# A change to a kernel

A Trainium2 kernel in Tile. Each change is traced through the code before it is run; then its result is given, and at the end why.

## The inputs

From the reference program:

~~~python
kernel_name = 'mk_adj_resnorm_d2_adj_512_8be6e3'
def setup_inputs(seed: int = 0):
    np.random.seed(seed)
    _w = jnp.asarray
    def _rec_inputs():
        import jax
        import jax.numpy as jnp
        _gk = jax.random.key(seed)
        x = -0.001547 + 1.001 * jax.random.normal(jax.random.fold_in(_gk, 1), (128, 128, 512), jnp.float32)
        _w = (1.0 + jnp.arange(128, dtype=jnp.float32)) ** -0.5
        _w = _w / _w.mean()
        _pij = jnp.clip(0.125 * _w[:, None] * _w[None, :], 0.0, 1.0)
        _a = jax.random.uniform(jax.random.fold_in(_gk, 2), (128, 128)) < _pij
        _a = jnp.logical_or(_a, jnp.swapaxes(_a, -1, -2))
        _a = jnp.logical_or(_a, jnp.eye(128, dtype=bool))
        _af = _a.astype(jnp.float32)
        _af = _af * jax.random.uniform(jax.random.fold_in(_gk, 3), (128, 128), jnp.float32, 0.05, 0.237401)
        adj = _af
        return x, adj
    x, adj = _rec_inputs()
    def _L0_gnn_setup():
        import jax, jax.numpy as jnp
        import numpy as np
        key = jax.random.key(seed)
        k1, k2, k3, k4 = jax.random.split(key, 4)
        B, D, N = (4, 128, 512)
        scale = 1.0 / np.sqrt(2 * D)
        x = jax.random.normal(k1, (B, D, N), dtype=jnp.float32)
        W1 = jax.random.normal(k2, (D, D), dtype=jnp.float32) * scale
        W2 = jax.random.normal(k3, (D, D), dtype=jnp.float32) * scale
        b = jax.random.normal(k4, (D,), dtype=jnp.float32) * scale
        return {'x': x, 'W1': W1, 'W2': W2, 'b': b}
    _L0_gnn_all = _L0_gnn_setup()
    _L0_gnn_in = {k: v for k, v in _L0_gnn_all.items() if k in ('b', )}
    del _L0_gnn_all
    def _L1_gnn_setup():
        import jax, jax.numpy as jnp
        import numpy as np
        B, N, D, H = (16, 1025, 512, 8)
        LN_EPS = 1e-05
        def _make_mask(key, n):
            n_proto = n - 1
            adj = jax.random.bernoulli(key, 0.03, (n_proto, n_proto)).astype(jnp.float32)
            adj = jnp.clip(adj + adj.T + jnp.eye(n_proto, dtype=jnp.float32), 0.0, 1.0)
            mask = jnp.zeros((n, n), dtype=jnp.float32)
            mask = mask.at[0, :].set(1.0).at[:, 0].set(1.0)
            mask = mask.at[1:, 1:].set(adj)
            return mask
        key = jax.random.key(seed)
        ks = jax.random.split(key, 7)
        s = 1.0 / np.sqrt(D)
        return {'x': jax.random.normal(ks[0], (B, N, D), dtype=jnp.float32), 'w_qkv': jax.random.uniform(ks[1], (D, 3 * D), dtype=jnp.float32, minval=-s, maxval=s), 'w_proj': jax.random.uniform(ks[2], (D, D), dtype=jnp.float32, minval=-s, maxval=s), 'b_proj': jnp.zeros((D,), dtype=jnp.float32), 'ln_gamma': jnp.ones((D,), dtype=jnp.float32), 'ln_beta': jnp.zeros((D,), dtype=jnp.float32), 'attn_mask': _make_mask(ks[3], N)}
    _L1_gnn_all = _L1_gnn_setup()
    _L1_gnn_in = {k: v for k, v in _L1_gnn_all.items() if k in ('w_qkv', 'w_proj', 'b_proj', 'ln_gamma', 'ln_beta', )}
    del _L1_gnn_all
    return {
        "x": x,
        "adj": adj,
        "L0_gnn_b": _L0_gnn_in["b"],
        "L1_gnn_w_qkv": _L1_gnn_in["w_qkv"],
        "L1_gnn_w_proj": _L1_gnn_in["w_proj"],
        "L1_gnn_b_proj": _L1_gnn_in["b_proj"],
        "L1_gnn_ln_gamma": _L1_gnn_in["ln_gamma"],
        "L1_gnn_ln_beta": _L1_gnn_in["ln_beta"],
    }
~~~

## The kernel

This version passes the check below.

~~~python
from contextlib import ExitStack
import concourse.bass as bass
import concourse.tile as tile
from concourse import mybir
from concourse.bass import ds, ts
from concourse.masks import make_identity
from concourse._compat import with_exitstack
F32 = mybir.dt.float32
AF = mybir.ActivationFunctionType
ALU = mybir.AluOpType
AX = mybir.AxisListType
@with_exitstack
def kernel_body(
    ctx: ExitStack,
    tc: tile.TileContext,
    x: bass.AP,
    adj: bass.AP,
    l0_b: bass.AP,
    w_qkv: bass.AP,
    w_proj: bass.AP,
    b_proj: bass.AP,
    ln_gamma: bass.AP,
    ln_beta: bass.AP,
    out: bass.AP,
):
    nc = tc.nc
    B, P, D = x.shape
    H = 8
    HD = D // H
    KC = D // P
    G = 4
    GT = G * P
    HT = GT // 2
    HE = D // 2
    NG = B // G
    NP = H // 2
    Q = 4
    QS = P // Q
    LA = 10
    EPS = 1e-5
    SCALE = HD ** -0.5
    const = ctx.enter_context(tc.tile_pool(name="const", bufs=1))
    sb = ctx.enter_context(tc.tile_pool(name="sb", bufs=1))
    small = ctx.enter_context(tc.tile_pool(name="small", bufs=4))
    dram = ctx.enter_context(tc.tile_pool(name="dram", bufs=3, space=bass.MemoryType.DRAM))
    psum = ctx.enter_context(tc.tile_pool(name="psum", bufs=1, space=bass.MemoryType.PSUM))
    pin = tc.keep_in_program_order
    def pe(*args, **kwargs):
        pin(nc.tensor.matmul(*args, **kwargs))
    def tt(eng, dst, a, b, op):
        pin(eng.tensor_tensor(dst, a, b, op))
    adj_sb = const.tile([P, P], F32, name="adj_sb")
    pin(nc.sync.dma_start(out=adj_sb, in_=adj))
    bias0 = const.tile([P, 1], F32, name="bias0")
    pin(nc.sync.dma_start(out=bias0, in_=l0_b.unsqueeze(1)))
    def broadcast(queue, name, src):
        t = const.tile([P, D], F32, name=name)
        pin(queue.dma_start(out=t, in_=src.partition_broadcast(P)))
        return t
    xs, pairs = {}, {}
    def load(q, *queues):
        tag, bufs = ("o", 3) if 2 <= q <= 4 else ("x", 2)
        pairs[q] = t = sb.tile([P, 2, D], F32, tag=tag, name=f"x_{q}", bufs=bufs)
        for j, queue in enumerate(queues):
            pin(queue.dma_start(out=t[:, j], in_=x[2 * q + j]))
        if not queues:
            pin(nc.sync.dma_start(out=t, in_=x[ds(2 * q, 2)].rearrange("j p d -> p j d")))
        for j in range(2):
            xs[2 * q + j] = t[:, j]
    def weight_load(w, src, col1, col2, cols, width):
        rows = src.rearrange("(d c p) e -> d p c e", d=2, p=P)
        for i, d, col in ((0, 0, col1), (3, 0, col2), (1, 1, col1), (2, 1, col2)):
            pin(
                nc.sync.dma_start(
                    out=w[:, i, :, ds(cols, width)], in_=rows[d, :, :, ds(col + cols, width)]
                )
            )
    def weight_sums(w, cols, width):
        t = w[:, :, :, ds(cols, width)]
        b11, b21, b22, b12 = (t[:, i] for i in range(4))
        tt(nc.gpsimd, t[:, 4], b12, b11, ALU.subtract)
        tt(nc.gpsimd, t[:, 6], b22, b12, ALU.subtract)
        tt(nc.gpsimd, t[:, 5], b22, t[:, 4], ALU.subtract)
        tt(nc.gpsimd, t[:, 3], b21, t[:, 5], ALU.subtract)
    WQK = [P, 7, 2, D]
    wqk = sb.tile(WQK, F32, tag="wqk", name="wqk")
    wv = const.tile([P, 7, 2, HE], F32, name="wv")
    wp = const.tile([P, 7, 2, HE], F32, name="wp")
    for q in range(2):
        load(q, nc.scalar, nc.sync)
    be_bc = broadcast(nc.scalar, "be_bc", ln_beta)
    weight_load(wqk, w_qkv, 0, D, 0, HE)
    load(2)
    weight_load(wqk, w_qkv, 0, D, HE, HE)
    load(3)
    ident = const.tile([P, P], F32, name="ident")
    make_identity(nc, ident)
    mhalf = const.tile([P, 1], F32, name="mhalf")
    pin(nc.gpsimd.memset(mhalf, -0.5))
    ones = const.tile([1, P], F32, name="ones")
    pin(nc.gpsimd.memset(ones, 1.0))
    adjT = const.tile([P, P], F32, name="adjT")
    pt0 = psum.tile([P, P], F32, tag="po", name="pt0")
    pin(nc.tensor.transpose(pt0, adj_sb, ident))
    pin(nc.vector.tensor_copy(adjT, pt0))
    mask = const.tile([P, P], F32, name="mask")
    pin(nc.vector.tensor_scalar(mask, adj_sb, 0.0, -3.0e38, ALU.is_equal, ALU.mult))
    class Unit:
        def __init__(self, name, lefts, mm, out):
            self.name, self.lefts, self.mm, self.out = name, lefts, mm, out
            self.banks, self.snaps = {}, {}
        def product(self, i):
            bank, first = {1: (1, True), 6: (1, False), 7: (1, False), 2: (2, True),
                           5: (3, True), 3: (3, False), 4: (4, True)}[i]
            if first:
                self.banks[bank] = psum.tile(
                    [P, 2, HT], F32, tag=f"b{bank}", name=f"b{bank}_{self.name}"
                )
            self.mm(self.banks[bank], i - 1, self.lefts[i], first)
        def snap(self, k):
            t = sb.tile([P, 2, HT], F32, tag=f"u{k}", name=f"u{k}_{self.name}")
            pin(nc.scalar.copy(t, self.banks[1]))
            self.snaps[k] = t
        def result(self, half, col):
            bank, k = {(0, 0): (2, 1), (0, 1): (3, 2), (1, 0): (4, 3), (1, 1): (3, 3)}[half, col]
            pin(
                nc.vector.tensor_tensor(
                    self.out[half, col], self.banks[bank], self.snaps[k], ALU.add
                )
            )
    def left_sums(name, a11, a12, a21, a22):
        s = [
            sb.tile([P, 2, HT], F32, tag=f"{name[0]}s{k}", name=f"s{k}_{name}") for k in range(1, 5)
        ]
        return dict(zip((1, 2, 3, 4, 5, 6, 7), (a11, a12, s[3], a22, s[0], s[1], s[2]))), (
            (s[0], a21, a22, ALU.add),
            (s[1], s[0], a11, ALU.subtract),
            (s[2], a11, a21, ALU.subtract),
            (s[3], a12, s[1], ALU.subtract),
        )
    def run_sums(sums, eng=None):
        for dst, a, b, op in sums:
            tt(eng or nc.gpsimd, dst, a, b, op)
    def weight_stationary(w, cols):
        def mm(bank, i, left, first):
            for k in range(2):
                for c in range(2):
                    pe(
                        bank[:, k],
                        lhsT=w[:, i, c, ds(cols + k * P, P)],
                        rhs=left[:, c],
                        start=first and k == 0 and c == 0,
                        stop=True,
                        skip_group_check=True,
                    )
        return mm
    def tokens_stationary(w):
        def mm(bank, i, left, first):
            for k in range(2):
                for c in range(2):
                    pe(
                        bank[:, k],
                        lhsT=left[:, c, ts(k, P)],
                        rhs=w[:, i, c],
                        start=first and k == 0 and c == 0,
                        stop=True,
                        skip_group_check=True,
                    )
        return mm
    NC = 6
    stat_of = {}
    def bn(src, mv, k):
        st = small.tile([P, 6], F32, tag="st", name=f"st_{k}_{mv.name}")
        pin(nc.vector.bn_stats(st, src))
        pin(nc.vector.bn_aggr(mv[:, k], st))
    def finish_stats(mv, keys):
        n = len(keys)
        if n == 0:
            return
        sh = small.tile([P, NC], F32, tag="sh", name=f"sh_{mv.name}")
        pin(nc.vector.tensor_scalar(sh[:, :n], mv[:, :n, 0], -1.0, None, ALU.mult))
        rs = small.tile([P, NC], F32, tag="rs", name=f"rs_{mv.name}")
        pin(nc.gpsimd.tensor_scalar(rs[:, :n], mv[:, :n, 1], EPS, None, ALU.add))
        tt(nc.gpsimd, rs[:, :n], rs[:, :n], mhalf.to_broadcast([P, n]), ALU.pow)
        tt(nc.gpsimd, sh[:, :n], sh[:, :n], rs[:, :n], ALU.mult)
        for k, key in enumerate(keys):
            stat_of[key] = rs[:, k : k + 1], sh[:, k : k + 1]
    def normalize(dst, src, key):
        rs, sh = stat_of.pop(key)
        pin(nc.scalar.activation(dst, src, AF.Identity, bias=sh, scale=rs))
    pas, rr, xts, x1T, spill = {}, {}, {}, {}, {}
    def l0_mm(f, tag="pa"):
        pas[f] = psum.tile([P, D], F32, tag=tag, name=f"pa_{f}")
        pe(pas[f], lhsT=adjT, rhs=xs[f], start=True, stop=True)
    def l0_max(f):
        amax = small.tile([P, 1], F32, tag="amax", name=f"amax_{f}")
        pin(nc.vector.tensor_reduce(amax, pas.pop(f), AX.X, ALU.max))
        rr[f] = small.tile([P, 1], F32, tag="r", name=f"r_{f}")
        pin(nc.vector.tensor_scalar(rr[f], amax, bias0, 0.0, ALU.add, ALU.max))
    def l0_add(f):
        pin(nc.scalar.activation(xs[f], xs[f], AF.Identity, bias=rr.pop(f)))
    def l0_norm(f):
        normalize(xs[f], xs[f], ("y", f))
    def x1T_tile(g):
        if g not in x1T:
            x1T[g] = sb.tile([P, 2, KC, 2, Q, QS], F32, tag="x1T", name=f"x1T_{g}", bufs=2)
        return x1T[g]
    def l0_transpose(q):
        xts[q] = sb.tile([P, Q, KC, 2, QS], F32, tag="xt", name=f"xt_{q}", bufs=2)
        for j in range(2):
            pin(
                nc.vector.transpose(
                    xts[q][:, :, :, j].rearrange("p q c b -> p c q b"),
                    xs[2 * q + j].rearrange("p (c q a) -> p c q a", c=KC, q=Q),
                )
            )
    def l0_transpose_pe(f):
        g, h, j = place(f)
        ps = psum.tile([P, KC, P], F32, tag=f"pss{j % 2}", name=f"pt_{f}")
        for c in range(KC):
            pin(nc.tensor.transpose(ps[:, c], xs[f][:, ts(c, P)], ident))
        pin(
            nc.vector.tensor_copy(x1T_tile(g)[:, h, :, j].rearrange("p c i b -> p c (i b)"), ps)
        )
    def l0_move(q, parts):
        g, h = divmod(q, 2)
        t = x1T_tile(g)[:, h].rearrange("p c j i b -> p (c j) i b")
        for k in parts:
            i, r = divmod(k, Q)
            pin(
                nc.sync.dma_start(
                    out=t[ds(r * QS, QS), :, i],
                    in_=xts[q][ds(i * QS, QS), r].rearrange("p c j b -> p (c j) b"),
                )
            )
    def l0_beta(q):
        t = pairs[q]
        tt(nc.gpsimd, t, t, be_bc.unsqueeze(1).to_broadcast([P, 2, D]), ALU.add)
    def l0_spill(q):
        spill[q] = dram.tile([P, 2, D], F32, tag="spill", name=f"spill_{q}", bufs=14)
        pin(nc.sync.dma_start(out=spill[q], in_=pairs.pop(q)))
    x_lefts, qk, vs = {}, {}, {}
    def x_sums(g):
        t = x1T[g].rearrange("p h c j i b -> p h c (j i b)")
        blocks = [t[:, h, ds(2 * d, 2)] for h in range(2) for d in range(2)]
        x_lefts[g], sums = left_sums(f"x_{g}", *blocks)
        return sums
    def qk_unit(g, q):
        for h in range(2):
            qk[g, q, h] = sb.tile(
                [P, 2, 2, HT], F32, tag=f"qk{h}", name=f"qk_{g}_{q}_{h}", bufs=2 + h
            )
        out = {(h, c): qk[g, q, h][:, c] for h in range(2) for c in range(2)}
        return Unit(f"qk_{g}_{q}", x_lefts[g], weight_stationary(wqk, 2 * q * P), out)
    def v_unit(g):
        for h in range(2):
            vs[g, h] = sb.tile([P, 2, D], F32, tag="v", name=f"v_{g}_{h}", bufs=2)
        out = {(h, c): vs[g, h][:, :, ds(c * HE, HE)] for h in range(2) for c in range(2)}
        return Unit(f"v_{g}", x_lefts.pop(g), tokens_stationary(wv), out)
    pss, prob, psums, pT, pos, oT = {}, {}, {}, {}, {}, {}
    nmax = {}
    def place(b):
        g, j = divmod(b, G)
        return g, j // 2, j % 2
    def scores(b, banks=("pss0", "pss1")):
        g, h, jj = place(b)
        pss[b] = [
            psum.tile([P, NP, P], F32, tag=tag, name=f"pss{par}_{b}")
            for par, tag in enumerate(banks)
        ]
        for pr in range(NP):
            for par in range(2):
                t = qk[g, pr // 2, h][ds(par * HD, HD), :, pr % 2, ts(jj, P)]
                pe(pss[b][par][:, pr], lhsT=t[:, 0], rhs=t[:, 1], start=True, stop=True)
    def softmax_max(b):
        s = sb.tile([P, 2, NP, P], F32, tag="s", name=f"s_{b}", bufs=2)
        for par in range(2):
            pin(
                nc.vector.scalar_tensor_tensor(
                    s[:, par],
                    pss[b][par],
                    SCALE,
                    mask.unsqueeze(1).to_broadcast([P, NP, P]),
                    ALU.mult,
                    ALU.add,
                )
            )
        del pss[b]
        prob[b] = s.rearrange("p a h m -> p (a h) m")
        nmax[b] = small.tile([P, H], F32, tag="nmax", name=f"nmax_{b}")
        pin(nc.vector.tensor_reduce(nmax[b], prob[b], AX.X, ALU.max, negate=True))
    def softmax_exp(b, heads=range(H)):
        if 0 in heads:
            psums[b] = small.tile([P, H], F32, tag="sums", name=f"sums_{b}")
        for i in heads:
            pin(
                nc.scalar.activation(
                    prob[b][:, i],
                    prob[b][:, i],
                    AF.Exp,
                    bias=nmax[b][:, i : i + 1],
                    accum_out=psums[b][:, i : i + 1],
                )
            )
    def softmax_div(b):
        rec = small.tile([P, H], F32, tag="rec", name=f"rec_{b}")
        pin(nc.vector.reciprocal(rec, psums.pop(b)))
        p = prob[b]
        tt(nc.vector, p, p, rec.unsqueeze(2).to_broadcast([P, H, P]), ALU.mult)
    us, hops = {}, {}
    def prob_transpose(b):
        us[b] = u = sb.tile([P, Q, H, QS], F32, tag="pu", name=f"pu_{b}", bufs=2)
        pin(
            nc.vector.transpose(
                u.rearrange("p q h b -> p h q b"),
                prob.pop(b).rearrange("p h (q a) -> p h q a", q=Q),
            )
        )
    def prob_write(b):
        hops[b] = dram.tile([Q, QS, Q, H * QS], F32, tag="hop", name=f"hop_{b}")
        pin(
            nc.sync.dma_start(
                out=hops[b].rearrange("i a q f -> (i a) (q f)"),
                in_=us.pop(b).rearrange("p q h b -> p (q h b)"),
            )
        )
    def prob_read(b):
        hop = hops.pop(b)
        pT[b] = sb.tile([P, Q, H, QS], F32, tag="pT", name=f"pT_{b}", bufs=2)
        for q in range(Q):
            pin(
                nc.sync.dma_start(
                    out=pT[b][ds(q * QS, QS)].rearrange("a i h b -> a i (h b)"),
                    in_=hop[:, :, q].rearrange("i a f -> a i f"),
                )
            )
    def prob_move(b):
        prob_transpose(b)
        prob_write(b)
        prob_read(b)
    def attend(b, tag="po"):
        g, h, jj = place(b)
        v, t = vs[g, h], pT.pop(b)
        pos[b] = psum.tile([P, NP, P], F32, tag=tag, name=f"po_{b}")
        for pr in range(NP):
            for par in range(2):
                pe(
                    pos[b][ds(par * HD, HD), pr],
                    lhsT=v[:, jj, ds((2 * pr + par) * HD, HD)],
                    rhs=t[:, :, par * NP + pr],
                    start=True,
                    stop=True,
                )
    def attend_copy(b):
        g, h, jj = place(b)
        if jj == 0:
            oT[g, h] = sb.tile([P, KC, HT], F32, tag="oT", name=f"oT_{g}_{h}", bufs=2)
        pin(nc.scalar.copy(oT[g, h][:, :, ts(jj, P)], pos.pop(b)))
    o_lefts, os_ = {}, {}
    def o_sums(g):
        blocks = [oT[g, h][:, ds(2 * d, 2)] for h in range(2) for d in range(2)]
        o_lefts[g], sums = left_sums(f"o_{g}", *blocks)
        return sums
    def o_unit(g):
        for h in range(2):
            os_[g, h] = sb.tile([P, 2, D], F32, tag="o", name=f"o_{g}_{h}", bufs=3)
        out = {(h, c): os_[g, h][:, :, ds(c * HE, HE)] for h in range(2) for c in range(2)}
        return Unit(f"o_{g}", o_lefts[g], tokens_stationary(wp), out)
    def last_load():
        t = sb.tile(WQK, F32, tag="wqk", name="wlast")
        w = t[:, :2].rearrange("p a b e -> p (a b) e")
        pin(nc.sync.dma_start(out=w, in_=w_proj.rearrange("(c p) e -> p c e", p=P)))
        return w, t[:, 2:].rearrange("p a b e -> p (a b) e")
    def add_bias(dst, cols):
        pe(dst, lhsT=ones, rhs=bp_bc[0:1, cols], start=False, stop=True, skip_group_check=True)
    def last_project(b, w, tag):
        g, h, jj = place(b)
        ps = psum.tile([P, D], F32, tag=tag, name=f"pp_{b}")
        for c in range(KC):
            pe(
                ps,
                lhsT=oT[g, h][:, c, ts(jj, P)],
                rhs=w[:, c],
                start=c == 0,
                stop=True,
                skip_group_check=True,
            )
        add_bias(ps, slice(0, D))
        os_[b] = ps
    zs, xr = {}, {}
    def o_of(b):
        g, h, jj = place(b)
        return os_[b] if b in os_ else os_[g, h][:, jj]
    def tail_bias(q):
        g, h = divmod(q, 2)
        t = os_[g, h]
        tt(nc.gpsimd, t, t, bp_bc.unsqueeze(1).to_broadcast([P, 2, D]), ALU.add)
    def tail_reload(q):
        xr[q] = sb.tile([P, 2, D], F32, tag="xr", name=f"xr_{q}", bufs=2)
        pin(nc.sync.dma_start(out=xr[q], in_=spill.pop(q)))
        for j in range(2):
            rs_[2 * q + j] = xr[q][:, j]
    def tail_reload_one(b, place):
        rs_[b] = place
        pin(nc.sync.dma_start(out=place, in_=spill[b // 2][:, b % 2]))
    rs_, zp = {}, {}
    def tail_inner(q):
        zp[q] = sb.tile([P, 2, D], F32, tag="z", name=f"z_{q}")
        for j in range(2):
            b = 2 * q + j
            normalize(zp[q][:, j], o_of(b), ("o", b))
            zs[b] = rs_[b]
    def tail_residual(q):
        z, r, (g, h) = zp.pop(q), xr.pop(q), divmod(q, 2)
        rs_pair[q] = r
        tt(nc.gpsimd, z, z, ga_bc.unsqueeze(1).to_broadcast([P, 2, D]), ALU.mult)
        tt(nc.gpsimd, z, z, os_[g, h], ALU.add)
        tt(nc.gpsimd, r, r, z, ALU.add)
    def tail_outer(q):
        for b in (2 * q, 2 * q + 1):
            normalize(zs[b], zs[b], ("z", b))
    def tail_store(q):
        pair = rs_pair.pop(q)
        pin(nc.sync.dma_start(out=out[ds(2 * q, 2)].rearrange("j p d -> p j d"), in_=pair))
    rs_pair, ends = {}, {}
    class Rows:
        def __getitem__(self, b):
            return o_of(b)
    o_rows = Rows()
    def z_tile(b):
        q, j = divmod(b, 2)
        tag, bufs = {58: ("x", 2), 59: ("x", 2), 60: ("z", 1), 61: ("xt", 2)}.get(q, ("xs", 1))
        if tag == "xs":
            zs[b] = sb.tile([P, D], F32, tag=f"xs{b - B + G + 1}", name=f"z_{b}")
            return
        if q not in ends:
            ends[q] = sb.tile([P, 2, D], F32, tag=tag, name=f"zl_{q}", bufs=bufs)
        zs[b] = ends[q][:, j]
    def tail_inner_one(b):
        z_tile(b)
        normalize(zs[b], o_of(b), ("o", b))
    def tail_residual_one(b):
        tt(nc.gpsimd, zs[b], zs[b], ga_bc, ALU.mult)
        tt(nc.gpsimd, zs[b], zs[b], o_of(b), ALU.add)
        tt(nc.gpsimd, zs[b], zs[b], rs_.pop(b), ALU.add)
    def tail_fused(b, mean):
        z_tile(b)
        z, o, (rs, _) = zs[b], o_of(b), stat_of.pop(("o", b))
        stt = nc.vector.scalar_tensor_tensor
        pin(stt(z, o, mean, ga_bc, ALU.subtract, ALU.mult))
        pin(stt(z, z, rs, o, ALU.mult, ALU.add))
        tt(nc.vector, z, z, rs_.pop(b), ALU.add)
    def tail_outer_one(b):
        z = zs.pop(b)
        normalize(z, z, ("z", b))
        pin(nc.sync.dma_start(out=out[b], in_=z))
    def stats(name, *items):
        mv = small.tile([P, NC, 2], F32, tag="mv", name=f"mv_{name}")
        for k, (kind, b) in enumerate(items):
            bn({"o": o_of, "z": zs.get, "y": xs.get}[kind](b), mv, k)
        finish_stats(mv, items)
        return mv
    for f, tag in enumerate(("pa", "po", "b3", "b4")):
        l0_mm(f, tag)
    mv = [small.tile([P, NC, 2], F32, tag="mv", name=f"mv_first_{k}") for k in range(2)]
    for f in range(G):
        l0_max(f)
        l0_add(f)
        if f > 0:
            bn(xs[f - 1], mv[(f - 1) // 2], (f - 1) % 2)
        if f == 2:
            finish_stats(mv[0], [("y", 0), ("y", 1)])
    bn(xs[3], mv[1], 1)
    finish_stats(mv[1], [("y", 2), ("y", 3)])
    weight_sums(wqk, 0, HE)
    weight_sums(wqk, HE, HE)
    for f in range(G):
        l0_norm(f)
    for f in range(G):
        l0_transpose_pe(f)
    sums = x_sums(0)
    cur = qk_unit(0, 0)
    load(4)
    weight_load(wv, w_qkv, 2 * D, 2 * D + HE, 0, HE)
    cur.product(1)
    cur.snap(1)
    cur.product(2)
    run_sums(sums, nc.vector)
    for q in range(2):
        l0_beta(q)
        l0_spill(q)
    cur.result(0, 0)
    cur.product(6)
    cur.snap(2)
    cur.product(5)
    for f, tag in zip(range(G, 2 * G), ("pa", "po", "pss0", "pss1")):
        l0_mm(f, tag)
    for f in range(G, 2 * G):
        l0_max(f)
        l0_add(f)
    cur.product(4)
    cur.product(7)
    stats("second", *(("y", f) for f in range(G, 2 * G)))
    before = cur
    cur = qk_unit(0, 1)
    load(5)
    weight_load(wp, w_proj, 0, HE, 0, HE)
    ga_bc = broadcast(nc.sync, "ga_bc", ln_gamma)
    bp_bc = broadcast(nc.sync, "bp_bc", b_proj)
    weight_sums(wv, 0, HE)
    before.snap(3)
    before.result(1, 1)
    before.result(1, 0)
    for f in range(G, G + 2):
        l0_norm(f)
    cur.product(1)
    cur.snap(1)
    cur.product(2)
    cur.result(0, 0)
    before.product(3)
    before.result(0, 1)
    for f in range(G + 2, 2 * G):
        l0_norm(f)
    cur.product(6)
    cur.snap(2)
    cur.product(5)
    for q in range(2, 4):
        l0_transpose(q)
    for q in range(2, 4):
        l0_beta(q)
        l0_move(q, range(Q * Q))
    for f, tag in ((8, "pa"), (9, "po")):
        l0_mm(f, tag)
        l0_max(f)
        l0_add(f)
    for q in range(2, 4):
        l0_spill(q)
    cur.product(4)
    cur.product(7)
    stats("third", ("y", 8), ("y", 9))
    before = cur
    def tails(p):
        return [q if q >= 0 else None for q in (p - 3, p - 4, p - 5)]
    for p in range(B // 2 - 3):
        g, ph = divmod(p, 2)
        a, b = 2 * p, 2 * p + 1
        first = v_unit(0) if p == 0 else qk_unit(g + 1, ph)
        n = p + 4 if p + 4 < B // 2 else None
        f = p + 5 if p + 5 < B // 2 else None
        ta, tb, to = tails(p)
        mv = small.tile([P, NC, 2], F32, tag="mv", name=f"mv_{p}")
        keys = []
        def one(kind, src, q):
            for t in (2 * q, 2 * q + 1):
                bn(src[t], mv, len(keys))
                keys.append((kind, t))
        if p > 0:
            attend(a - 2)
            before.snap(3)
            attend_copy(a - 2)
            attend(b - 2, "pa")
            attend_copy(b - 2)
            scores(a)
            scores(b, ("po", "pa"))
        else:
            before.snap(3)
        before.result(1, 1)
        if ph == 0 and p > 0:
            run_sums(xsums[2:3])
        if ph == 0 and ta is not None:
            tail_bias(ta)
        if ph == 0 and g > 0:
            run_sums(o_sums(g - 1))
        if n is not None:
            for j in range(2):
                l0_norm(2 * n + j)
        if tb is not None:
            tail_inner(tb)
            tail_residual(tb)
        if p > 0:
            softmax_max(a)
        before.result(1, 0)
        if p > 0:
            softmax_max(b)
        first.product(1)
        first.snap(1)
        first.product(2)
        if p > 0:
            softmax_exp(a)
        first.result(0, 0)
        before.product(3)
        before.result(0, 1)
        if p == 0:
            scores(a)
            scores(b, ("po", "pa"))
            softmax_max(a)
            softmax_max(b)
            softmax_exp(a)
        if ph == 0 and p > 0:
            run_sums(xsums[3:])
        if n is not None:
            l0_transpose(n)
            l0_move(n, range(8))
            l0_beta(n)
        if ph == 1 and ta is not None:
            tail_bias(ta)
        first.product(6)
        softmax_exp(b, range(4))
        first.snap(2)
        softmax_exp(b, range(4, H))
        first.product(5)
        first.product(4)
        first.product(7)
        softmax_div(a)
        prob_transpose(a)
        prob_write(a)
        if n is not None:
            l0_move(n, range(8, 11))
        prob_read(a)
        if ph == 1 and tb is not None:
            one("z", zs, tb)
        if ph == 0 and ta is not None:
            one("o", o_rows, ta)
        first.snap(3)
        softmax_div(b)
        prob_transpose(b)
        prob_write(b)
        if n is not None:
            l0_move(n, range(11, 14))
        prob_read(b)
        first.result(1, 1)
        first.result(1, 0)
        if f is not None:
            for j in range(2):
                l0_mm(2 * f + j, f"pss{j}")
        if to is not None:
            tail_outer(to)
            tail_store(to)
        if n is not None:
            l0_move(n, range(14, 16))
            l0_spill(n)
        if ta is not None:
            tail_reload(ta)
        if p + 6 < B // 2:
            load(p + 6)
        if p == 0:
            weight_sums(wp, 0, HE)
            xsums = x_sums(1)
            run_sums(xsums[:3])
            second = qk_unit(1, 0)
        else:
            second = v_unit(g + 1) if ph else o_unit(g - 1)
        second.product(1)
        second.snap(1)
        second.product(2)
        if f is not None:
            for j in range(2):
                l0_max(2 * f + j)
                l0_add(2 * f + j)
        if ph == 0 and tb is not None:
            one("z", zs, tb)
        if ph == 1 and ta is not None:
            one("o", o_rows, ta)
        first.product(3)
        first.result(0, 1)
        second.product(6)
        second.snap(2)
        second.product(5)
        second.result(0, 0)
        second.product(4)
        second.product(7)
        if p == 0:
            run_sums(xsums[3:])
        if f is not None:
            one("y", xs, f)
        finish_stats(mv, keys)
        if ph == 1 and g + 2 < NG:
            xsums = x_sums(g + 2)
            run_sums(xsums[:2])
        before = second
    L = B - 1
    p = B // 2 - 3
    a, b = 2 * p, 2 * p + 1
    first = qk_unit(NG - 1, 1)
    attend(a - 2)
    before.snap(3)
    attend_copy(a - 2)
    attend(b - 2, "pa")
    attend_copy(b - 2)
    scores(a)
    scores(b, ("po", "pa"))
    before.result(1, 1)
    tail_inner(p - 4)
    tail_residual(p - 4)
    softmax_max(a)
    before.result(1, 0)
    softmax_max(b)
    first.product(1)
    first.snap(1)
    first.product(2)
    softmax_exp(a)
    first.result(0, 0)
    before.product(3)
    before.result(0, 1)
    first.product(6)
    softmax_exp(b, range(4))
    first.snap(2)
    softmax_exp(b, range(4, H))
    first.product(5)
    first.product(4)
    first.product(7)
    for q in (p - 3, p - 2):
        tail_bias(q)
    softmax_div(a)
    prob_move(a)
    mv = small.tile([P, NC, 2], F32, tag="mv", name="mv_last")
    bn(zs[2 * p - 8], mv, 0)
    bn(zs[2 * p - 7], mv, 1)
    first.snap(3)
    softmax_div(b)
    prob_move(b)
    first.result(1, 1)
    first.result(1, 0)
    tail_outer(p - 5)
    tail_store(p - 5)
    tail_reload(p - 3)
    second = v_unit(NG - 1)
    second.product(1)
    second.snap(1)
    second.product(2)
    for k in range(4):
        bn(o_of(2 * p - 6 + k), mv, 2 + k)
    finish_stats(mv, [("z", 2 * p - 8), ("z", 2 * p - 7)] + [("o", 2 * p - 6 + k) for k in range(4)])
    first.product(3)
    first.result(0, 1)
    scores(L - 3)
    softmax_max(L - 3)
    second.product(6)
    second.snap(2)
    second.product(5)
    softmax_exp(L - 3)
    second.result(0, 0)
    second.product(4)
    second.product(7)
    wlast, room = last_load()
    for t in (L - 9, L - 8):
        tail_reload_one(t, room[:, t - L + 9])
    before = second
    attend(L - 5)
    before.snap(3)
    attend_copy(L - 5)
    attend(L - 4, "pa")
    attend_copy(L - 4)
    sums = o_sums(NG - 2)
    cur = o_unit(NG - 2)
    scores(L - 2)
    before.result(1, 1)
    run_sums(sums)
    tail_outer(p - 4)
    for t in (L - 11, L - 10):
        tail_inner_one(t)
        tail_residual_one(t)
    softmax_max(L - 2)
    before.result(1, 0)
    cur.product(1)
    cur.snap(1)
    cur.product(2)
    for k in range(2):
        add_bias(cur.banks[2][:, k], slice(0, HE))
    before.product(3)
    for t in (L - 9, L - 8):
        tail_inner_one(t)
    softmax_div(L - 3)
    prob_move(L - 3)
    softmax_exp(L - 2)
    tail_store(p - 4)
    for t in range(L - 7, L + 1):
        tail_reload_one(t, room[:, t - L + 9])
    cur.result(0, 0)
    before.result(0, 1)
    scores(L - 1)
    cur.product(4)
    for k in range(2):
        add_bias(cur.banks[4][:, k], slice(0, HE))
    cur.product(6)
    cur.snap(2)
    cur.product(5)
    for k in range(2):
        add_bias(cur.banks[3][:, k], slice(HE, D))
    cur.product(7)
    for t in (L - 9, L - 8):
        tail_residual_one(t)
    softmax_div(L - 2)
    prob_move(L - 2)
    softmax_max(L - 1)
    attend(L - 3)
    attend_copy(L - 3)
    last_project(L - 3, wlast, "b2")
    scores(L)
    mv = small.tile([P, NC, 2], F32, tag="mv", name="mv_last_1")
    bn(zs[L - 11], mv, 0)
    softmax_max(L)
    softmax_exp(L - 1)
    bn(zs[L - 10], mv, 1)
    finish_stats(mv, [("z", L - 11), ("z", L - 10)])
    cur.snap(3)
    attend(L - 2, "pa")
    attend_copy(L - 2)
    last_project(L - 2, wlast, "b1")
    softmax_exp(L)
    softmax_div(L - 1)
    prob_move(L - 1)
    cur.result(1, 1)
    cur.result(1, 0)
    cur.product(3)
    stats("last_2", ("o", L - 5), ("o", L - 4))
    for t in (L - 11, L - 10):
        tail_outer_one(t)
    for t in (L - 5, L - 4):
        tail_inner_one(t)
        tail_residual_one(t)
    softmax_div(L)
    prob_move(L)
    cur.result(0, 1)
    attend(L - 1)
    attend_copy(L - 1)
    last_project(L - 1, wlast, "b4")
    mv3 = stats("last_3", ("o", L - 3), ("o", L - 2), ("o", L - 7), ("o", L - 6))
    stats("last_4", ("z", L - 9), ("z", L - 8))
    for t in (L - 7, L - 6):
        tail_inner_one(t)
        tail_residual_one(t)
    for t in (L - 9, L - 8):
        tail_outer_one(t)
    tail_fused(L - 3, mv3[:, 0, 0:1])
    tail_fused(L - 2, mv3[:, 1, 0:1])
    attend(L, "pa")
    attend_copy(L)
    last_project(L, wlast, "b3")
    mv5 = stats("last_5", ("o", L - 1), ("z", L - 3), ("z", L - 2))
    mv6 = stats("last_6", ("o", L), ("z", L - 5), ("z", L - 4))
    tail_fused(L - 1, mv5[:, 0, 0:1])
    for t in (L - 3, L - 2):
        tail_outer_one(t)
    tail_fused(L, mv6[:, 0, 0:1])
    for t in (L - 5, L - 4):
        tail_outer_one(t)
    stats("last_7", ("z", L - 1), ("z", L - 7), ("z", L - 6))
    stats("last_8", ("z", L))
    for t in (L - 1, L - 7, L - 6, L):
        tail_outer_one(t)
_INS = [
    "x",
    "adj",
    "L0_gnn_b",
    "L1_gnn_w_qkv",
    "L1_gnn_w_proj",
    "L1_gnn_b_proj",
    "L1_gnn_ln_gamma",
    "L1_gnn_ln_beta",
]
_OUTS = [((128, 128, 512), "float32")]
def kernel(**inputs):
    import numpy as _np
    import concourse.bacc as _bacc
    import concourse.tile as _tile
    from concourse import mybir as _mybir
    from concourse.bass_utils import run_bass_kernel_spmd as _run
    nc = _bacc.Bacc("TRN2", target_bir_lowering=False, num_devices=1)
    arrays, args = {}, []
    for name in _INS:
        a = _np.ascontiguousarray(inputs[name])
        arrays[f"in_{name}_dram"] = a
        args.append(
            nc.dram_tensor(
                f"in_{name}_dram", a.shape, _mybir.dt.from_np(a.dtype), kind="ExternalInput"
            ).ap()
        )
    for i, (shape, dtype) in enumerate(_OUTS):
        dt = _mybir.dt.from_np(_np.dtype(dtype))
        args.append(nc.dram_tensor(f"out_{i}_dram", shape, dt, kind="ExternalOutput").ap())
    with _tile.TileContext(nc) as tc:
        kernel_body(tc, *args)
    r = _run(nc, [arrays], core_ids=[0])
    got = tuple(r.results[0][f"out_{i}_dram"] for i in range(len(_OUTS)))
    return got[0]
~~~

## The check

Each version is built for the chip and then run in the instruction-level simulator with its race detector on. The run must end, and the outputs must be finite and agree with the reference within bounds. A version can fail by a data race, a semaphore race, a deadlock, NaN or inf, wrong values, a read of memory that it has not written, or a refusal by the build. The simulator fills memory that was never written with NaN and refuses most reads of bytes that still belong to an earlier tile. Tile gives a tile its slot at its first write; tiles of one tag take their slots in the order in which the code first writes them, while other ready work may be reordered; a deadlock over slots is found when the kernel is built. The race detector takes semaphore waits and drains, with what follows from them, as order. Queue order serves between TensorE's matmuls and transposes, except in the row-tile case below; on another engine it does not order a compute instruction's write after an earlier compute instruction's read, whatever the distance. It also counts as data races, when nothing orders them, two engines on one PSUM bank and 32-partition quadrant, reads included; two matmuls from different row tiles of one tiling mode into one bank and quadrant; and two Pool instructions in which different Q7 cores both read or both write the same 16 partitions, the cores being counted from each operand's start partition. A wait on an engine's compute instruction covers its earlier compute instructions. Most reads of SBUF or PSUM bytes last written under another tensor's name are refused, padding included.

## Change 1, to the kernel above

~~~diff
--- before.py
+++ after.py
@@ -188,7 +188,7 @@
     def normalize(dst, src, key):
         rs, sh = stat_of.pop(key)
         pin(nc.scalar.activation(dst, src, AF.Identity, bias=sh, scale=rs))
-    pas, rr, xts, x1T, spill = {}, {}, {}, {}, {}
+    pas, rr, xts, xhops, x1T, spill = {}, {}, {}, {}, {}, {}
     def l0_mm(f, tag="pa"):
         pas[f] = psum.tile([P, D], F32, tag=tag, name=f"pa_{f}")
         pe(pas[f], lhsT=adjT, rhs=xs[f], start=True, stop=True)
@@ -222,15 +222,24 @@
         pin(
             nc.vector.tensor_copy(x1T_tile(g)[:, h, :, j].rearrange("p c i b -> p c (i b)"), ps)
         )
-    def l0_move(q, parts):
-        g, h = divmod(q, 2)
-        t = x1T_tile(g)[:, h].rearrange("p c j i b -> p (c j) i b")
-        for k in parts:
-            i, r = divmod(k, Q)
+    def l0_write(q):
+        xhops[q] = dram.tile([Q, Q, QS, KC * 2 * QS], F32, tag="xhop", name=f"xhop_{q}")
+        t = xts.pop(q).rearrange("p q c j b -> p q (c j b)")
+        for i in range(Q):
             pin(
                 nc.sync.dma_start(
-                    out=t[ds(r * QS, QS), :, i],
-                    in_=xts[q][ds(i * QS, QS), r].rearrange("p c j b -> p (c j) b"),
+                    out=xhops[q][i].rearrange("q a f -> a q f"), in_=t[ds(i * QS, QS)]
+                )
+            )
+    def l0_read(q):
+        g, h = divmod(q, 2)
+        hop = xhops.pop(q)
+        t = x1T_tile(g)[:, h].rearrange("p c j i b -> p (c j) i b")
+        for i in range(Q):
+            pin(
+                nc.sync.dma_start(
+                    out=t[:, :, i],
+                    in_=hop[i].rearrange("q a (c b) -> (q a) c b", b=QS),
                 )
             )
     def l0_beta(q):
@@ -354,7 +363,8 @@
     def attend_copy(b):
         g, h, jj = place(b)
         if jj == 0:
-            oT[g, h] = sb.tile([P, KC, HT], F32, tag="oT", name=f"oT_{g}_{h}", bufs=2)
+            tag = "x" if (g, h) == (NG - 2, 0) else "oT"
+            oT[g, h] = sb.tile([P, KC, HT], F32, tag=tag, name=f"oT_{g}_{h}", bufs=2)
         pin(nc.scalar.copy(oT[g, h][:, :, ts(jj, P)], pos.pop(b)))
     o_lefts, os_ = {}, {}
     def o_sums(g):
@@ -363,7 +373,8 @@
         return sums
     def o_unit(g):
         for h in range(2):
-            os_[g, h] = sb.tile([P, 2, D], F32, tag="o", name=f"o_{g}_{h}", bufs=3)
+            tag, bufs = ("x", 2) if (g, h) == (NG - 2, 0) else ("o", 3)
+            os_[g, h] = sb.tile([P, 2, D], F32, tag=tag, name=f"o_{g}_{h}", bufs=bufs)
         out = {(h, c): os_[g, h][:, :, ds(c * HE, HE)] for h in range(2) for c in range(2)}
         return Unit(f"o_{g}", o_lefts[g], tokens_stationary(wp), out)
     def last_load():
@@ -429,7 +440,7 @@
     o_rows = Rows()
     def z_tile(b):
         q, j = divmod(b, 2)
-        tag, bufs = {58: ("x", 2), 59: ("x", 2), 60: ("z", 1), 61: ("xt", 2)}.get(q, ("xs", 1))
+        tag, bufs = {58: ("xt", 2), 59: ("xt", 2), 60: ("z", 1), 61: ("qk0", 2)}.get(q, ("xs", 1))
         if tag == "xs":
             zs[b] = sb.tile([P, D], F32, tag=f"xs{b - B + G + 1}", name=f"z_{b}")
             return
@@ -476,7 +487,7 @@
     weight_sums(wqk, HE, HE)
     for f in range(G):
         l0_norm(f)
-    for f in range(G):
+    for f in range(2):
         l0_transpose_pe(f)
     sums = x_sums(0)
     cur = qk_unit(0, 0)
@@ -484,6 +495,8 @@
     weight_load(wv, w_qkv, 2 * D, 2 * D + HE, 0, HE)
     cur.product(1)
     cur.snap(1)
+    for f in range(2, G):
+        l0_transpose_pe(f)
     cur.product(2)
     run_sums(sums, nc.vector)
     for q in range(2):
@@ -513,9 +526,9 @@
     before.result(1, 0)
     for f in range(G, G + 2):
         l0_norm(f)
+    cur.product(2)
     cur.product(1)
     cur.snap(1)
-    cur.product(2)
     cur.result(0, 0)
     before.product(3)
     before.result(0, 1)
@@ -526,9 +539,10 @@
     cur.product(5)
     for q in range(2, 4):
         l0_transpose(q)
+        l0_write(q)
+        l0_beta(q)
     for q in range(2, 4):
-        l0_beta(q)
-        l0_move(q, range(Q * Q))
+        l0_read(q)
     for f, tag in ((8, "pa"), (9, "po")):
         l0_mm(f, tag)
         l0_max(f)
@@ -541,7 +555,8 @@
     before = cur
     def tails(p):
         return [q if q >= 0 else None for q in (p - 3, p - 4, p - 5)]
-    for p in range(B // 2 - 3):
+    LAST = B // 2 - 4
+    for p in range(LAST + 1):
         g, ph = divmod(p, 2)
         a, b = 2 * p, 2 * p + 1
         first = v_unit(0) if p == 0 else qk_unit(g + 1, ph)
@@ -570,64 +585,68 @@
         if ph == 0 and ta is not None:
             tail_bias(ta)
         if ph == 0 and g > 0:
-            run_sums(o_sums(g - 1))
+            sums = o_sums(g - 1)
+            run_sums(sums[:3])
         if n is not None:
             for j in range(2):
                 l0_norm(2 * n + j)
         if tb is not None:
             tail_inner(tb)
-            tail_residual(tb)
         if p > 0:
             softmax_max(a)
         before.result(1, 0)
         if p > 0:
             softmax_max(b)
-        first.product(1)
-        first.snap(1)
-        first.product(2)
-        if p > 0:
+            first.product(1)
+            first.snap(1)
+            first.product(2)
             softmax_exp(a)
+        else:
+            first.product(2)
+            first.product(1)
+            first.snap(1)
         first.result(0, 0)
         before.product(3)
         before.result(0, 1)
+        if ph == 0 and p > 0:
+            run_sums(xsums[3:])
+        if ph == 0 and g > 0:
+            run_sums(sums[3:])
+        if tb is not None:
+            tail_residual(tb)
+        if n is not None:
+            l0_transpose(n)
+            l0_write(n)
+            l0_beta(n)
+        if ph == 1 and ta is not None:
+            tail_bias(ta)
+        first.product(6)
         if p == 0:
+            first.snap(2)
             scores(a)
             scores(b, ("po", "pa"))
             softmax_max(a)
             softmax_max(b)
             softmax_exp(a)
-        if ph == 0 and p > 0:
-            run_sums(xsums[3:])
-        if n is not None:
-            l0_transpose(n)
-            l0_move(n, range(8))
-            l0_beta(n)
-        if ph == 1 and ta is not None:
-            tail_bias(ta)
-        first.product(6)
-        softmax_exp(b, range(4))
-        first.snap(2)
-        softmax_exp(b, range(4, H))
+            softmax_exp(b)
+        else:
+            softmax_exp(b, range(4))
+            first.snap(2)
+            softmax_exp(b, range(4, H))
         first.product(5)
         first.product(4)
         first.product(7)
+        if n is not None:
+            l0_read(n)
         softmax_div(a)
-        prob_transpose(a)
-        prob_write(a)
-        if n is not None:
-            l0_move(n, range(8, 11))
-        prob_read(a)
+        prob_move(a)
         if ph == 1 and tb is not None:
             one("z", zs, tb)
         if ph == 0 and ta is not None:
             one("o", o_rows, ta)
         first.snap(3)
         softmax_div(b)
-        prob_transpose(b)
-        prob_write(b)
-        if n is not None:
-            l0_move(n, range(11, 14))
-        prob_read(b)
+        prob_move(b)
         first.result(1, 1)
         first.result(1, 0)
         if f is not None:
@@ -637,32 +656,32 @@
             tail_outer(to)
             tail_store(to)
         if n is not None:
-            l0_move(n, range(14, 16))
             l0_spill(n)
         if ta is not None:
             tail_reload(ta)
         if p + 6 < B // 2:
             load(p + 6)
         if p == 0:
-            weight_sums(wp, 0, HE)
             xsums = x_sums(1)
             run_sums(xsums[:3])
             second = qk_unit(1, 0)
+        elif p == LAST:
+            second = qk_unit(g + 1, 1)
         else:
             second = v_unit(g + 1) if ph else o_unit(g - 1)
-        second.product(1)
+        for i in (1, 2) if f is not None else (2, 1):
+            second.product(i)
         second.snap(1)
-        second.product(2)
         if f is not None:
             for j in range(2):
                 l0_max(2 * f + j)
                 l0_add(2 * f + j)
+        first.product(3)
+        first.result(0, 1)
         if ph == 0 and tb is not None:
             one("z", zs, tb)
         if ph == 1 and ta is not None:
             one("o", o_rows, ta)
-        first.product(3)
-        first.result(0, 1)
         second.product(6)
         second.snap(2)
         second.product(5)
@@ -671,6 +690,8 @@
         second.product(7)
         if p == 0:
             run_sums(xsums[3:])
+        if p == 1:
+            weight_sums(wp, 0, HE)
         if f is not None:
             one("y", xs, f)
         finish_stats(mv, keys)
@@ -679,171 +700,159 @@
             run_sums(xsums[:2])
         before = second
     L = B - 1
-    p = B // 2 - 3
-    a, b = 2 * p, 2 * p + 1
-    first = qk_unit(NG - 1, 1)
-    attend(a - 2)
+    po_pa = ("po", "pa")
+    def biased(unit, i):
+        unit.product(i)
+        bank, cols = {2: (2, slice(0, HE)), 5: (3, slice(HE, D)), 4: (4, slice(0, HE))}[i]
+        for k in range(2):
+            add_bias(unit.banks[bank][:, k], cols)
+    before, o_u, v_u = second, o_unit(NG - 3), v_unit(NG - 1)
+    attend(L - 7)
     before.snap(3)
-    attend_copy(a - 2)
-    attend(b - 2, "pa")
-    attend_copy(b - 2)
-    scores(a)
-    scores(b, ("po", "pa"))
+    attend_copy(L - 7)
+    attend(L - 6, "pa")
+    attend_copy(L - 6)
+    scores(L - 5)
+    scores(L - 4, po_pa)
     before.result(1, 1)
-    tail_inner(p - 4)
-    tail_residual(p - 4)
-    softmax_max(a)
+    tail_inner(B // 2 - 7)
+    softmax_max(L - 5)
     before.result(1, 0)
-    softmax_max(b)
-    first.product(1)
-    first.snap(1)
-    first.product(2)
-    softmax_exp(a)
-    first.result(0, 0)
+    softmax_max(L - 4)
+    o_u.product(1)
+    o_u.snap(1)
+    biased(o_u, 2)
+    softmax_exp(L - 5)
+    o_u.result(0, 0)
     before.product(3)
     before.result(0, 1)
-    first.product(6)
-    softmax_exp(b, range(4))
-    first.snap(2)
-    softmax_exp(b, range(4, H))
-    first.product(5)
-    first.product(4)
-    first.product(7)
-    for q in (p - 3, p - 2):
-        tail_bias(q)
-    softmax_div(a)
-    prob_move(a)
-    mv = small.tile([P, NC, 2], F32, tag="mv", name="mv_last")
-    bn(zs[2 * p - 8], mv, 0)
-    bn(zs[2 * p - 7], mv, 1)
-    first.snap(3)
-    softmax_div(b)
-    prob_move(b)
-    first.result(1, 1)
-    first.result(1, 0)
-    tail_outer(p - 5)
-    tail_store(p - 5)
-    tail_reload(p - 3)
-    second = v_unit(NG - 1)
-    second.product(1)
-    second.snap(1)
-    second.product(2)
-    for k in range(4):
-        bn(o_of(2 * p - 6 + k), mv, 2 + k)
-    finish_stats(mv, [("z", 2 * p - 8), ("z", 2 * p - 7)] + [("o", 2 * p - 6 + k) for k in range(4)])
-    first.product(3)
-    first.result(0, 1)
+    tail_residual(B // 2 - 7)
+    o_u.product(6)
     scores(L - 3)
+    softmax_exp(L - 4, range(4))
+    o_u.snap(2)
+    softmax_exp(L - 4, range(4, H))
+    softmax_div(L - 5)
+    prob_move(L - 5)
+    biased(o_u, 5)
     softmax_max(L - 3)
-    second.product(6)
-    second.snap(2)
-    second.product(5)
-    softmax_exp(L - 3)
-    second.result(0, 0)
-    second.product(4)
-    second.product(7)
+    scores(L - 2, po_pa)
+    biased(o_u, 4)
+    o_u.product(7)
+    softmax_exp(L - 3, range(4))
+    o_u.snap(3)
+    softmax_exp(L - 3, range(4, H))
+    softmax_div(L - 4)
+    prob_move(L - 4)
+    softmax_max(L - 2)
+    o_u.result(1, 1)
+    o_u.result(1, 0)
+    tail_outer(B // 2 - 8)
+    tail_store(B // 2 - 8)
+    tail_reload(B // 2 - 6)
     wlast, room = last_load()
-    for t in (L - 9, L - 8):
+    for t in range(L - 9, L + 1):
         tail_reload_one(t, room[:, t - L + 9])
-    before = second
+    v_u.product(2)
+    v_u.product(1)
+    v_u.snap(1)
+    o_u.product(3)
+    softmax_exp(L - 2, range(4))
+    o_u.result(0, 1)
+    v_u.result(0, 0)
+    v_u.product(6)
+    v_u.snap(2)
+    softmax_exp(L - 2, range(4, H))
+    v_u.product(5)
+    v_u.product(4)
+    v_u.product(7)
+    softmax_div(L - 3)
+    prob_transpose(L - 3)
+    prob_write(L - 3)
+    stats(
+        "last_1",
+        ("z", L - 13), ("z", L - 12), ("o", L - 11), ("o", L - 10), ("o", L - 9), ("o", L - 8),
+    )
     attend(L - 5)
-    before.snap(3)
+    v_u.snap(3)
     attend_copy(L - 5)
     attend(L - 4, "pa")
     attend_copy(L - 4)
-    sums = o_sums(NG - 2)
-    cur = o_unit(NG - 2)
-    scores(L - 2)
-    before.result(1, 1)
-    run_sums(sums)
-    tail_outer(p - 4)
-    for t in (L - 11, L - 10):
+    prob_read(L - 3)
+    scores(L - 1)
+    v_u.result(1, 1)
+    for t in range(L - 11, L - 7):
         tail_inner_one(t)
-        tail_residual_one(t)
-    softmax_max(L - 2)
-    before.result(1, 0)
-    cur.product(1)
-    cur.snap(1)
-    cur.product(2)
-    for k in range(2):
-        add_bias(cur.banks[2][:, k], slice(0, HE))
-    before.product(3)
-    for t in (L - 9, L - 8):
-        tail_inner_one(t)
-    softmax_div(L - 3)
-    prob_move(L - 3)
-    softmax_exp(L - 2)
-    tail_store(p - 4)
-    for t in range(L - 7, L + 1):
-        tail_reload_one(t, room[:, t - L + 9])
-    cur.result(0, 0)
-    before.result(0, 1)
-    scores(L - 1)
-    cur.product(4)
-    for k in range(2):
-        add_bias(cur.banks[4][:, k], slice(0, HE))
-    cur.product(6)
-    cur.snap(2)
-    cur.product(5)
-    for k in range(2):
-        add_bias(cur.banks[3][:, k], slice(HE, D))
-    cur.product(7)
-    for t in (L - 9, L - 8):
-        tail_residual_one(t)
+    tail_residual_one(L - 11)
+    softmax_max(L - 1)
+    scores(L, po_pa)
+    v_u.result(1, 0)
+    run_sums(o_sums(NG - 2))
+    o_u = o_unit(NG - 2)
+    o_u.product(1)
+    o_u.snap(1)
+    biased(o_u, 2)
     softmax_div(L - 2)
     prob_move(L - 2)
-    softmax_max(L - 1)
+    softmax_exp(L - 1)
+    softmax_max(L)
+    o_u.result(0, 0)
+    v_u.product(3)
+    v_u.result(0, 1)
+    for t in range(L - 10, L - 7):
+        tail_residual_one(t)
+    o_u.product(6)
+    softmax_exp(L, range(4))
+    o_u.snap(2)
+    softmax_exp(L, range(4, H))
+    biased(o_u, 5)
+    biased(o_u, 4)
+    o_u.product(7)
+    softmax_div(L - 1)
+    prob_move(L - 1)
     attend(L - 3)
+    o_u.snap(3)
     attend_copy(L - 3)
-    last_project(L - 3, wlast, "b2")
-    scores(L)
-    mv = small.tile([P, NC, 2], F32, tag="mv", name="mv_last_1")
-    bn(zs[L - 11], mv, 0)
-    softmax_max(L)
-    softmax_exp(L - 1)
-    bn(zs[L - 10], mv, 1)
-    finish_stats(mv, [("z", L - 11), ("z", L - 10)])
-    cur.snap(3)
     attend(L - 2, "pa")
     attend_copy(L - 2)
-    last_project(L - 2, wlast, "b1")
-    softmax_exp(L)
-    softmax_div(L - 1)
-    prob_move(L - 1)
-    cur.result(1, 1)
-    cur.result(1, 0)
-    cur.product(3)
-    stats("last_2", ("o", L - 5), ("o", L - 4))
-    for t in (L - 11, L - 10):
-        tail_outer_one(t)
+    tail_outer(B // 2 - 7)
+    tail_store(B // 2 - 7)
+    o_u.result(1, 1)
+    softmax_div(L)
+    prob_move(L)
+    o_u.result(1, 0)
+    o_u.product(3)
+    o_u.result(0, 1)
+    stats("last_2", ("o", L - 5), ("o", L - 4), ("z", L - 11), ("z", L - 10))
+    last_project(L - 3, wlast, "b2")
+    last_project(L - 2, wlast, "pss0")
     for t in (L - 5, L - 4):
         tail_inner_one(t)
         tail_residual_one(t)
-    softmax_div(L)
-    prob_move(L)
-    cur.result(0, 1)
     attend(L - 1)
     attend_copy(L - 1)
-    last_project(L - 1, wlast, "b4")
-    mv3 = stats("last_3", ("o", L - 3), ("o", L - 2), ("o", L - 7), ("o", L - 6))
-    stats("last_4", ("z", L - 9), ("z", L - 8))
+    for t in (L - 11, L - 10):
+        tail_outer_one(t)
+    last_project(L - 1, wlast, "pss1")
+    stats("last_3", ("z", L - 9), ("z", L - 8), ("o", L - 7), ("o", L - 6))
+    mv = stats("last_4", ("o", L - 3), ("o", L - 2))
     for t in (L - 7, L - 6):
         tail_inner_one(t)
         tail_residual_one(t)
+    attend(L, "pa")
+    attend_copy(L)
+    last_project(L, wlast, "b1")
     for t in (L - 9, L - 8):
         tail_outer_one(t)
-    tail_fused(L - 3, mv3[:, 0, 0:1])
-    tail_fused(L - 2, mv3[:, 1, 0:1])
-    attend(L, "pa")
-    attend_copy(L)
-    last_project(L, wlast, "b3")
-    mv5 = stats("last_5", ("o", L - 1), ("z", L - 3), ("z", L - 2))
-    mv6 = stats("last_6", ("o", L), ("z", L - 5), ("z", L - 4))
-    tail_fused(L - 1, mv5[:, 0, 0:1])
+    tail_fused(L - 3, mv[:, 0, 0:1])
+    tail_fused(L - 2, mv[:, 1, 0:1])
+    mv = stats("last_5", ("o", L - 1), ("z", L - 5), ("z", L - 4))
+    mv2 = stats("last_6", ("o", L), ("z", L - 3), ("z", L - 2))
+    tail_fused(L - 1, mv[:, 0, 0:1])
+    for t in (L - 5, L - 4):
+        tail_outer_one(t)
+    tail_fused(L, mv2[:, 0, 0:1])
     for t in (L - 3, L - 2):
-        tail_outer_one(t)
-    tail_fused(L, mv6[:, 0, 0:1])
-    for t in (L - 5, L - 4):
         tail_outer_one(t)
     stats("last_7", ("z", L - 1), ("z", L - 7), ("z", L - 6))
     stats("last_8", ("z", L))
~~~

### Trace

1. Hunks in order.
 - `l0_move` becomes `l0_write` (SBUF `xt` to DRAM `xhop`) and `l0_read` (`xhop` to `x1T`).
 - `oT_30_0` and `os_30_0` move to tag `x` (bufs 2).
 - `z_tile` moves pairs 58 and 59 to `xt` and pair 61 to `qk0`.
 - Prologue: transposes of frames 2 and 3 follow `product(1)`; one unit runs product 2 before 1; `l0_write`/`l0_read` replace the moves.
 - Loop: same range under the name `LAST=60`; o sums split, `tail_residual` later, p=0 reordered, `wp` sums at p=1, `second` at p=60 is `qk_unit(31,1)`.
 - Epilogue rewritten: o unit 29, v unit 31, o unit 30, biases added in PSUM, last projections in `b2`, `pss0`, `pss1`, `b1`.

2. Does the hop keep the permutation? The old move put `xts[q][i*32.., r]` at `t[r*32.., :, i]`. The new write stores `t[ds(i*QS, QS)]`, shape [32,4,256], into `xhops[q][i]` as "q a f -> a q f". So hop[i][r][a] holds the row of partition i*32+a, block r. The read takes "(q a) c b" into `t[:, :, i]`, [128,8,32], so partition r*32+a gets it, with c the old (c j). Identical. Each read depends on the DRAM tile, which Tile tracks, and the Trainium skill's DMA page says that only the completion semaphore orders dependent DMAs; Tile generates that wait. The four writes fill all four i blocks. Closed.

3. Is half of `x1T_0` read before it is written? `product(1)` takes a11, which is `t[:, 0, 0:2]`, from frames 0 and 1, transposed first. a21/a22 are first read by `run_sums`, after frames 2 and 3. `x1T_2` is first written at p=0 in `l0_read(4)`, after `first.product(1,2,4)` of v unit 0, the last direct readers of `x1T_0`. At p=59 `l0_read(63)` fills `x1T_31`, then `x_sums(31)` reads it. No gap.

4. Unit banks are single buffers: next product 1 needs the previous `snap(3)`, product 2 the previous `result(0,0)`, product 5 `result(0,1)`, product 4 `result(1,0)`.
 - Prologue, product 2 then 1: `before.result(0,0)` and `before.snap(3)` precede both.
 - p=0: `before.product(3)` and `result(0,1)` come before `first.snap(2)` and `product(5)`.
 - Epilogue o unit 29: qk(31,1) `snap(3)`, both (1,x) results and `product(3)`/`result(0,1)` precede 1, 4 and 5.
 - v unit 31: `product(5)` follows `o_u.result(0,1)`; `product(1)` follows `o_u.snap(3)`.
 - o unit 30: `product(5)` follows `v_u.result(0,1)`.
 Snaps u1..u3 obey the same lines: `v_u.snap(2)` comes after `o_u.result(0,1)`. No cycle.

5. Biases: columns 0:256 go to banks 2 and 4, which `result` uses for col 0; 256:512 to bank 3, used for both col-1 results. `tail_bias` stops at ta=57 (p=60), so pairs 58..61 get the bias once. The extra matmuls use start=False on columns that the product's matmuls have already written since the bank's start, so they add. `bp_bc[0:1]` against `ones` [1,128] is K=1. Values hold.

6. Tag `x`: the last loads are 62 and 63; `l0_spill(63)` is at p=59. `oT_30_0` is first written by `attend_copy(120)`, then `os_30_0` by `o_u.result(0,0)`. All are 4 KiB per partition. Tag `oT`: 29_0 and 29_1 stay until unit 29's products; 30_1 (frame 122) comes after them; 31_0 at frame 124 takes the other slot; 31_1 at frame 126 follows `biased(o_u, 4)`, the last reader of 30_1. Tag `o`: 29_0 and 29_1 follow the residuals of 56 and 57; 30_1 is third. Every release precedes its claim.

7. Tag `qk1` (bufs 3): 30_0_1, 30_1_1 and 31_0_1 are live; 31_1_1 is written at `before.result(1, 1)`, after `scores(122)` and `scores(123)`. `qk0`: `zl_61` is written after `scores(124)` and `scores(125)`. `xt`: zl_58/59 after `l0_write(63)`. `z`: zl_60 after `tail_residual(57)`. `xs1..4`: `tail_fused` after v unit 31. `wqk`: `last_load` after `before.product(3)`. Room indices t-118 run 0..9, which fits [128,10,512]. Reloads find spills 59..63, since only 58 was popped.

8. Tag `v`: 31_0 follows `attend(120)` and `attend(121)`; 31_1 follows `attend(122)` and `attend(123)`. Tag `s`: `softmax_max(124)` follows `prob_move(122)`, 125 follows 123, 126 follows `prob_transpose(124)`, 127 follows `prob_move(125)`. PSUM: `scores(124)` follows `softmax_max(122)`; `scores(127)` in po/pa follows both copies; `attend(124)` follows `softmax_max(127)`. The final projections follow `result(0,0)`, `softmax_max(126)` and `snap(3)`. Readers on another engine are waited for by those releases.

9. Tag `pT` (bufs 2): is there a deadlock? At `prob_move(L - 1)` the tiles 124 and 125 are both live, since `attend(L - 3)` is two lines later. `prob_read(126)` on the sync queue therefore waits for a PE instruction later in the text. `attend(124)` needs pT_124, read before `scores(126)`; the `po` bank, freed by `softmax_max(127)`; and v results. None depends on sync work after `prob_read(126)`. PE products before it need DVE and ScalarE results; DVE `prob_transpose(126)` needs a `pu` slot freed by `prob_write(124)`, earlier on sync. The kernel before the change has the same inversion: at p=0 `l0_move(4, range(8))` claims `x1T_0`'s slot before `first.product(4)` reads it. So the pin holds per engine. `prob_read(127)` comes after `attend(125)`. The wait is one-way.

10. Statistics tiles have four slots per tag. `last_5` can take `last_1`'s: `tail_outer(57)` and the inner norms 116..119 are earlier. `last_6` can take `last_2`'s: norms 122, 123 and outer 116, 117 are done. `last_7` and `last_8` can take `last_3`'s and `last_4`'s, both consumed. `last_1` has six items, NC=6. Each z item follows its residual, e.g. `("z", L - 3)` after `tail_fused(L - 3)`. Frames 0..127 are all stored: pairs to 57, then 116..127 singly.

11. Pool work: `weight_sums(wp)` at p=1 precedes its first use in o unit 0 at p=2. The split sums: s4 is written after `before.product(3)` and read by the unit's own product 3. Operands all start at partition 0, so the cores match.

12. No fault was found. The riskiest access is the pT_126 claim ahead of `attend(L - 3)`, closed by that attend needing nothing later from the sync queue. The version is expected to pass; the leading residue is a slot deadlock.

Verdict before the run: it passes the check (chance of passing: 84 in 100).

### Result

The version passed the check. It also gave the right result on a Trainium2 chip.

## Why change 1 passed

A near version deadlocked:

~~~text
DeadlockException: Deadlock detected!
Tile qk_31_1_1_15846 (needed by I-15944, InstTensorTensor from kernel.py::127) is waiting for a slot of tag 'qk1' of pool 'sb' (bufs=3); all of that tag's slots are held by qk_30_0_1_15187, qk_30_1_1_15444, qk_31_0_1_15676.
Tile oT_30_0_15912 (needed by I-15913, InstTensorCopy from kernel.py::365) is waiting for a slot of tag 'oT' of pool 'sb' (bufs=2); all of that tag's slots are held by oT_29_0_15457, oT_29_1_15689.
Tile pss0_123_15934 (needed by I-15936, InstMatmult from kernel.py::49) is waiting for a slot of tag 'po' of pool 'psum' (bufs=1); all of that tag's slots are held by po_120_15901.
[cut]
~~~

From that version to this one:

~~~diff
--- before.py
+++ after.py
@@ -224,19 +224,21 @@
         )
     def l0_write(q):
-        xhops[q] = dram.tile([Q, QS, Q, KC * 2 * QS], F32, tag="xhop", name=f"xhop_{q}")
-        pin(
-            nc.sync.dma_start(
-                out=xhops[q].rearrange("i a q f -> (i a) (q f)"),
-                in_=xts.pop(q).rearrange("p q c j b -> p (q c j b)"),
-            )
-        )
+        xhops[q] = dram.tile([Q, Q, QS, KC * 2 * QS], F32, tag="xhop", name=f"xhop_{q}")
+        t = xts.pop(q).rearrange("p q c j b -> p q (c j b)")
+        for i in range(Q):
+            pin(
+                nc.sync.dma_start(
+                    out=xhops[q][i].rearrange("q a f -> a q f"), in_=t[ds(i * QS, QS)]
+                )
+            )
     def l0_read(q):
         g, h = divmod(q, 2)
         hop = xhops.pop(q)
-        for r in range(Q):
+        t = x1T_tile(g)[:, h].rearrange("p c j i b -> p (c j) i b")
+        for i in range(Q):
             pin(
                 nc.sync.dma_start(
-                    out=x1T_tile(g)[ds(r * QS, QS), h].rearrange("a c j i b -> a i (c j) b"),
-                    in_=hop[:, :, r].rearrange("i a (c b) -> a i c b", b=QS),
+                    out=t[:, :, i],
+                    in_=hop[i].rearrange("q a (c b) -> (q a) c b", b=QS),
                 )
             )
@@ -362,5 +364,6 @@
         g, h, jj = place(b)
         if jj == 0:
-            oT[g, h] = sb.tile([P, KC, HT], F32, tag="oT", name=f"oT_{g}_{h}", bufs=2)
+            tag = "x" if (g, h) == (NG - 2, 0) else "oT"
+            oT[g, h] = sb.tile([P, KC, HT], F32, tag=tag, name=f"oT_{g}_{h}", bufs=2)
         pin(nc.scalar.copy(oT[g, h][:, :, ts(jj, P)], pos.pop(b)))
     o_lefts, os_ = {}, {}
@@ -371,5 +374,5 @@
     def o_unit(g):
         for h in range(2):
-            tag, bufs = ("x", 2) if g == NG - 2 else ("o", 3)
+            tag, bufs = ("x", 2) if (g, h) == (NG - 2, 0) else ("o", 3)
             os_[g, h] = sb.tile([P, 2, D], F32, tag=tag, name=f"o_{g}_{h}", bufs=bufs)
         out = {(h, c): os_[g, h][:, :, ds(c * HE, HE)] for h in range(2) for c in range(2)}
~~~

The easiest place to break was the slot for `oT_30_0`. The kernel before the change ran o unit 29's direct `oT` products inside the loop at p=60, before `attend_copy(120)`. Now `second = qk_unit(g + 1, 1)` takes that place, and unit 29's products stand after `scores(L - 4, po_pa)`. When `attend_copy(L - 7)` runs, both `oT` slots (bufs=2) therefore still hold unit 29's inputs.

The near version kept `tag="oT"`, and its message shows the cycle. The copy I-15913 waits for an `oT` slot held by `oT_29_0` and `oT_29_1`. Until it runs, `po_120` keeps the `po` bank, so matmul I-15936 for `pss0_123` waits. Unit 29's products, which free the `oT` slots, are pinned behind it on the TensorEngine. `qk_31_1_1` waits as well, since scores 122 and 123 free its slots.

`tag = "x" if (g, h) == (NG - 2, 0) else "oT"` breaks the loop: `oT_30_0` takes an `x` slot freed after `l0_spill(62)`. `os_30_0` takes the other, so `o_unit` sends `os_30_1` back to tag `o`. `oT_30_1` comes only after unit 29's products. The rule, from the code and the message: a slot's release must not be pinned behind an instruction that waits for its claimant.

The trace in hindsight. The forecast was right. Step 6 decided it: it put `oT_30_0` on `x` and noted that 29_0 and 29_1 "stay until unit 29's products", but it did not draw the po/oT cycle that this avoids. Step 12 called the pT_126 claim riskiest; the near version's message shows the `oT_30_0` claim.

Step 9 is false in "two lines later": `attend(L - 3)` is the very next line after `prob_move(L - 1)`. Step 7 is false in "only 58 was popped": `tail_reload` pops spills 0 to 57 in the loop and 58 after it; 59 to 63 do remain.

The build settles step 9's doubt about the pT slot. The chip's right result is a separate run.

To carry over. When a unit's products move later on a pinned engine queue, check for each tag they release whether a claimant of that slot must run before an instruction queued ahead of those products.
